# Start-up rework: decay factor from Exp and Ln only, key products and gate strip in halves, reordered opening plan, and a later fifth product in the paired FFN blocks

A Trainium2 kernel in raw Bass for eight cores, reviewed for correctness before it was run.

## The reference

~~~python
import numpy as np
import jax
import jax.numpy as jnp
def _softmax(x, axis=-1):
    return jax.nn.softmax(x, axis=axis)
def _gelu(x):
    return jax.nn.gelu(x, approximate=True)
def _silu(x):
    return jax.nn.silu(x)
def _sigmoid(x):
    return jax.nn.sigmoid(x)
def _layernorm(x, axis=-1, eps=1e-5):
    m = jnp.mean(x, axis=axis, keepdims=True)
    v = jnp.var(x, axis=axis, keepdims=True)
    return (x - m) / jnp.sqrt(v + eps)
def _scatter_add(tgt, idx, src, axis=0):
    return tgt.at[idx].add(src)
def _segment_sum(src, seg, n):
    return jax.ops.segment_sum(src, seg, n)
kernel_name = 'mk_sandwich_d1_jaxref_1024_ee0b01'
def setup_inputs(seed: int = 0):
    np.random.seed(seed)
    _w = jnp.asarray
    def _L0_attn_setup():
        import jax, jax.numpy as jnp
        import numpy as np
        DIM = 1024
        def _circ_conv(x, key):
            D = x.shape[-1]
            return jnp.fft.irfft(jnp.fft.rfft(x, axis=-1) * jnp.fft.rfft(key), n=D, axis=-1)
        def _circ_corr(x, key):
            D = x.shape[-1]
            return jnp.fft.irfft(jnp.fft.rfft(x, axis=-1) * jnp.conj(jnp.fft.rfft(key)), n=D, axis=-1)
        key = jax.random.key(seed)
        k0, k1, k2 = jax.random.split(key, 3)
        B, T, D = (4, 2048, DIM)
        x = jax.random.normal(k0, (B, T, D), dtype=jnp.float32)
        bind_key = jax.random.normal(k1, (D,), dtype=jnp.float32) * 0.02
        unbind_key = jax.random.normal(k2, (D,), dtype=jnp.float32) * 0.02
        gate = jnp.ones((1,), dtype=jnp.float32)
        decay = jnp.asarray(0.9, dtype=jnp.float32)
        return {'x': x, 'bind_key': bind_key, 'unbind_key': unbind_key, 'gate': gate, 'decay': decay}
    _L0_attn_in = _L0_attn_setup()
    def _L0_ffn_setup():
        import jax, jax.numpy as jnp
        import numpy as np
        DIM = 1024
        HIDDEN = 3072
        SCALE = 1.0 / 127.0
        def _dequant(w_int, dtype):
            return w_int.astype(dtype) * jnp.asarray(SCALE, dtype)
        key = jax.random.key(seed)
        k_x, k_g, k_u, k_d = jax.random.split(key, 4)
        x = jax.random.normal(k_x, (4, 2048, DIM), dtype=jnp.float32)
        w_gate = jax.random.randint(k_g, (HIDDEN, DIM), -127, 128, dtype=jnp.int32)
        w_up = jax.random.randint(k_u, (HIDDEN, DIM), -127, 128, dtype=jnp.int32)
        w_down = jax.random.randint(k_d, (DIM, HIDDEN), -127, 128, dtype=jnp.int32)
        return {'x': x, 'w_gate': w_gate, 'w_up': w_up, 'w_down': w_down}
    _L0_ffn_in = _L0_ffn_setup()
    _d = {
        "L0_attn_x": _L0_attn_in["x"],
        "L0_attn_bind_key": _L0_attn_in["bind_key"],
        "L0_attn_unbind_key": _L0_attn_in["unbind_key"],
        "L0_attn_gate": _L0_attn_in["gate"],
        "L0_attn_decay": _L0_attn_in["decay"],
        "L0_ffn_w_gate": _L0_ffn_in["w_gate"],
        "L0_ffn_w_up": _L0_ffn_in["w_up"],
        "L0_ffn_w_down": _L0_ffn_in["w_down"],
    }
    _x0 = _d["L0_attn_x"]
    _d["L0_attn_x"] = jax.random.normal(jax.random.fold_in(jax.random.key(seed), 1), (8, 2048, 1024), dtype=_x0.dtype)
    del _x0
    return _d
def reference(L0_attn_x, L0_attn_bind_key, L0_attn_unbind_key, L0_attn_gate, L0_attn_decay, L0_ffn_w_gate, L0_ffn_w_up, L0_ffn_w_down):
    def _L0_attn_ref(x, bind_key, unbind_key, gate, decay):
        import jax, jax.numpy as jnp
        import numpy as np
        DIM = 1024
        def _circ_conv(x, key):
            D = x.shape[-1]
            return jnp.fft.irfft(jnp.fft.rfft(x, axis=-1) * jnp.fft.rfft(key), n=D, axis=-1)
        def _circ_corr(x, key):
            D = x.shape[-1]
            return jnp.fft.irfft(jnp.fft.rfft(x, axis=-1) * jnp.conj(jnp.fft.rfft(key)), n=D, axis=-1)
        B, T, D = x.shape
        bound = _circ_conv(x, bind_key)
        d = jax.nn.sigmoid(decay)
        pos = jnp.arange(T, dtype=x.dtype)
        diff = pos[:, None] - pos[None, :]
        causal = diff >= 0
        decay_matrix = jnp.where(causal, d ** jnp.maximum(diff, 0.0), 0.0)
        hologram = jnp.einsum('ts,bsd->btd', decay_matrix, bound)
        retrieved = _circ_corr(hologram, unbind_key)
        return x + gate * retrieved
    def _L0_ffn_ref(x, w_gate, w_up, w_down):
        import jax, jax.numpy as jnp
        import numpy as np
        DIM = 1024
        HIDDEN = 3072
        SCALE = 1.0 / 127.0
        def _dequant(w_int, dtype):
            return w_int.astype(dtype) * jnp.asarray(SCALE, dtype)
        wg = _dequant(w_gate, x.dtype)
        wu = _dequant(w_up, x.dtype)
        wd = _dequant(w_down, x.dtype)
        gate = jnp.einsum('bsd,hd->bsh', x, wg)
        up = jnp.einsum('bsd,hd->bsh', x, wu)
        h = jax.nn.silu(gate) * up
        return jnp.einsum('bsh,dh->bsd', h, wd)
    x = L0_attn_x
    x = x + _layernorm(_L0_attn_ref(_layernorm(x, axis=-1), L0_attn_bind_key, L0_attn_unbind_key, L0_attn_gate, L0_attn_decay), axis=-1)
    x = x + _layernorm(_L0_ffn_ref(_layernorm(x, axis=-1), L0_ffn_w_gate, L0_ffn_w_up, L0_ffn_w_down), axis=-1)
    return x
~~~

## The kernel before

This version passed the check below.

~~~python
import itertools
import numpy as np
from contextlib import ExitStack
import concourse.bass as bass
import concourse.mybir as mybir
from concourse.bass_utils import run_bass_kernel_spmd
F32 = mybir.dt.float32
F16 = mybir.dt.float16
BF16 = mybir.dt.bfloat16
I32 = mybir.dt.int32
AF = mybir.ActivationFunctionType
ALU = mybir.AluOpType
TN = 16
ND = 8
NH = 24
NSLOT = 4
EPS = 1e-5
INV_D = 1.0 / 1024.0
INV127 = 1.0 / 127.0
class Prog:
    def __init__(self, nc, es):
        self.nc, self.es = nc, es
        self.q = {k: [] for k in ("tensor", "vector", "scalar", "gpsimd", "sync")}
        self.sem, self.val, self.seen = {}, {}, {}
        for k in ("tensor", "vector", "scalar", "gpsimd"):
            self.new_sem(k)
    def new_sem(self, name):
        self.sem[name] = self.es.enter_context(self.nc.semaphore("s_" + name))
        self.val[name] = 0
    def wait(self, eng, *toks):
        for tok in toks:
            if tok is None:
                continue
            if isinstance(tok, list):
                self.wait(eng, *tok)
                continue
            name, v = tok
            if self.seen.get((eng, name), 0) >= v:
                continue
            self.seen[(eng, name)] = v
            self.q[eng].append(lambda e, s=self.sem[name], v=v: e.wait_ge(s, v))
    def put(self, eng, fn, *toks, sig=True):
        self.wait(eng, *toks)
        if not sig:
            self.q[eng].append(fn)
            return None
        self.val[eng] += 1
        self.q[eng].append(lambda e, f=fn, s=self.sem[eng]: f(e).then_inc(s, 1))
        return (eng, self.val[eng])
    def dma(self, eng, out, in_, name, *toks):
        if name not in self.sem:
            self.new_sem(name)
        self.wait(eng, *toks)
        self.val[name] += 16
        self.q[eng].append(lambda e, o=out, i=in_, s=self.sem[name]: e.dma_start(out=o, in_=i).then_inc(s, 16))
        return (name, self.val[name])
def build_nc():
    nc = bass.Bass("TRN2", target_bir_lowering=False)
    xin = nc.dram_tensor("xin", [TN, 128, 1024], F32, kind="ExternalInput")
    hki = nc.dram_tensor("hki", [128, 789], F32, kind="ExternalInput")
    csti = nc.dram_tensor("csti", [128, 256], F16, kind="ExternalInput")
    csei = nc.dram_tensor("csei", [128, 384], F16, kind="ExternalInput")
    cspi = nc.dram_tensor("cspi", [128, 512], F16, kind="ExternalInput")
    idni = nc.dram_tensor("idni", [128, 128], F16, kind="ExternalInput")
    scai = nc.dram_tensor("scai", [128, 2], F32, kind="ExternalInput")
    wgu = nc.dram_tensor("wgu", [NH, 128, 2048], I32, kind="ExternalInput")
    wdt = nc.dram_tensor("wdt", [128, NH * 1024], I32, kind="ExternalInput")
    out = nc.dram_tensor("out", [TN, 128, 1024], F32, kind="ExternalOutput")
    es = ExitStack()
    P = Prog(nc, es)
    top = [16512]
    def at(name, cols, dt, nbytes, off=None):
        if off is None:
            off = top[0]
            top[0] += (nbytes + 31) // 32 * 32
        return nc.alloc_sbuf_tensor_at(name, [128, cols], dt, offset=off), off
    X, XOFF = [], []
    for t in range(TN):
        h, o = at(f"x{t}", 1024, F32, 4096)
        X.append(h)
        XOFF.append(o)
    X2T, _ = at("x2t", 8192, F16, 16384)
    H, HOFF = [], []
    for e in range(NH):
        h, o = at(f"h{e}", 1024, F16, 2048)
        H.append(h)
        HOFF.append(o)
    WD, _ = at("wd", NH * 1024, F16, NH * 2048)
    WGU, WOFF = [], []
    for i in range(3):
        wt, o = at(f"wgu{i}", 2048, F16, 4096)
        WGU.append(wt)
        WOFF.append(o)
    V, VOFF = [], []
    for i in range(2):
        h, o = at(f"v{i}", 1024, F32, 4096)
        V.append(h)
        VOFF.append(o)
    X2S, X2SOFF = at("x2s", 1024, F16, 2048)
    SIL = [at(f"sil{i}", 512, F16, 1024)[0] for i in range(2)]
    G, GOFF = at("g", 1408, BF16, 2816)
    PW, _ = at("pw", 512, F32, 2048)
    L, _ = at("l", 512, F16, 1024)
    IDN, _ = at("idn", 128, F16, 256)
    STA, _ = at("sta", 12 * 8, F32, 48 * 8)
    MV, _ = at("mv", 2 * TN, F32, 8 * TN)
    col = lambda n, w=TN: at(n, w, F32, 4 * w)[0]
    SCA, SIG, LND, S8 = col("sca", 2), col("sig", 1), col("lnd", 1), col("s8", 8)
    Z, NHF = col("z", 1), col("nhf", 1)
    R1, NB1 = col("r1"), col("nb1")
    SV, SQV, R2, NC2 = col("sv"), col("sqv"), col("r2"), col("nc2")
    SX, SQX, R3, NB3 = col("sx"), col("sqx"), col("r3"), col("nb3")
    MA, TA, MB, TB, GF = col("ma"), col("ta"), col("mb"), col("tb"), col("gf")
    assert top[0] <= 229368, top[0]
    LF, _ = at("lf", 512, F32, 2048, HOFF[0])
    CST, _ = at("cst", 256, F16, 512, HOFF[1])
    CSE, _ = at("cse", 384, F16, 768, HOFF[1] + 512)
    HKF, _ = at("hkf", 789, F32, 3156, HOFF[2])
    WARM, _ = at("warm", 512, BF16, 1024, HOFF[5])
    HK, _ = at("hk", 789, BF16, 1578, HOFF[8])
    CSP, _ = at("csp", 512, F16, 1024, HOFF[9])
    WGU.append(at("wgu3", 2048, F16, 4096, HOFF[12])[0])
    XH = [[at(f"xh{c}_{i}", 1024, F16, 2048, HOFF[b + i])[0] for i in range(4)] for c, b in enumerate((20, 12, 20, 20))]
    ZT = [at(f"zt{c}", 4096, BF16, 8192, HOFF[b])[0] for c, b in enumerate((16, 8, 16, 16))]
    JNK = [at(f"jnk{i}", 1024, BF16, 2048, HOFF[6 + i])[0] for i in range(2)]
    JNK.append(at("jnk2", 1024, BF16, 2048, X2SOFF)[0])
    X2S1, _ = at("x2s1", 1024, F16, 2048, HOFF[4])
    WP = [[at(f"wp{i}{j}", 2048, F16, 4096, o)[0] for j, o in enumerate(oo)]
          for i, oo in enumerate(((XOFF[0], XOFF[1]), (XOFF[2], XOFF[3]), (XOFF[7], HOFF[22])))]
    WPH, _ = at("wph", 8192, F16, 16384, HOFF[16])
    WS = [[at(f"ws{i}{j}", 1536, F16, 3072, XOFF[4] + 6144 * i + 3072 * j)[0] for j in range(2)] for i in range(2)]
    HB = H[0:22] + [at(f"hb{i}", 1024, F16, 2048, XOFF[2] + 2048 * i)[0] for i in range(2)]
    T2, T3, T4 = WGU[0], WGU[1], WGU[2]
    U1 = [at(f"u1{j}", 512, F32, 2048, o)[0] for j, o in enumerate((GOFF, VOFF[0]))]
    U2 = [at(f"u2{j}", 512, F32, 2048, o)[0] for j, o in enumerate((GOFF + 2048, VOFF[0] + 2048))]
    U3 = [at(f"u3{j}", 512, F32, 2048, o)[0] for j, o in enumerate((X2SOFF, VOFF[1]))]
    SILP = SIL + [at(f"silp{i}", 512, F16, 1024, VOFF[1] + 2048 + 1024 * i)[0] for i in range(2)]
    ps = lambda n, cols, dt: es.enter_context(nc.psum_tensor(n, [128, cols], dt))
    PA, PB, PC = ps("pa", 1024, F32), ps("pb", 1024, F32), ps("pc", 1024, F32)
    PS = ps("psc", 512, F32)
    PT = ps("pt", 1024, F16)
    ld_sca = P.dma("scalar", SCA[:], scai[:, :], "sca")
    ld_cst = P.dma("scalar", CST[:], csti[:, :], "cst")
    ld_x = []
    for t in range(TN):
        ld_x.append(P.dma("sync", X[t][:], xin[t, :, :], f"x{t}",
                          ld_x[t - 5] if t >= 5 else (ld_x[0] if t == 2 else None)))
        if t == 0:
            ld_hk = P.dma("sync", HKF[:], hki[:, :], "hk")
        if t == 1:
            ld_cse = P.dma("sync", CSE[:], csei[:, :], "cse")
        if t == 3:
            ld_csp = P.dma("sync", CSP[:], cspi[:, :], "csp")
            ld_idn = P.dma("sync", IDN[:], idni[:, :], "idn")
    ms_w = P.put("vector", lambda e: e.memset(WARM[:], 0.0))
    ms_nh = P.put("gpsimd", lambda e: e.memset(NHF[:], -0.5))
    ms_z = P.put("vector", lambda e: e.memset(Z[:], 0.0))
    free = {n: None for n in ("pa0", "pa1", "pb0", "pb1", "pc", "ps", "pt")}
    def warm(n):
        for i in range(n):
            free["pb0"] = P.put("tensor", lambda e: e.matmul(
                PB[:, 0:512], WARM[:, 0:128], WARM[:], start=True, stop=True), ms_w, sig=(i == n - 1))
    t = P.put("scalar", lambda e: e.activation(SIG[:], SCA[:, 0:1], AF.Sigmoid, bias=Z[:], scale=1.0), ld_sca, ms_z)
    t = P.put("vector", lambda e: e.tensor_scalar(SIG[:], SIG[:], 1e-18, None, ALU.max), t)
    t = P.put("scalar", lambda e: e.activation(LND[:], SIG[:], AF.Ln, bias=Z[:], scale=1.0), t)
    tk_lf = P.put("scalar", lambda e: e.activation(LF[:, 0:128], CST[:, 0:128], AF.Exp, bias=Z[:], scale=LND[:]), t, ld_cst)
    def key_cast():
        tk["hk"] = P.put("vector", lambda e: e.tensor_copy(HK[:], HKF[:]), ld_hk)
    def key_products():
        for fc in range(2):
            for a in range(ND):
                tk["pg"] = P.put("tensor", lambda e, fc=fc, a=a: e.matmul(
                    PC[:, 512 * fc:512 * fc + 512], HK[:, 135 * fc + a:135 * fc + a + 128],
                    HK[:, 270 + a:270 + a + 512], start=(a == 0), stop=(a == ND - 1)),
                    tk["hk"], sig=(a == ND - 1))
    tk = {}
    warm(28)
    st = [None] * TN
    ln1 = [None] * TN
    xh = [None] * TN
    scan = [[None] * ND for _ in range(4)]
    zt = [[None] * ND for _ in range(4)]
    s8 = [None] * 4
    retr = [None] * TN
    vv = [None] * TN
    sq = [None] * TN
    lna = [None] * TN
    x1 = [None] * TN
    c2 = [None] * TN
    sqx = [None] * TN
    ln2 = [None] * TN
    x2 = [None] * TN
    x2t = [None] * TN
    evt = [None] * TN
    def ln_stats(t):
        P.put("vector", lambda e: e.bn_stats(STA[:, 12 * (t % 8):12 * (t % 8) + 6], X[t][:, 0:512]), ld_x[t], sig=False)
        a = P.put("vector", lambda e: e.bn_stats(STA[:, 12 * (t % 8) + 6:12 * (t % 8) + 12], X[t][:, 512:1024]))
        st[t] = P.put("vector", lambda e: e.bn_aggr(MV[:, 2 * t:2 * t + 2], STA[:, 12 * (t % 8):12 * (t % 8) + 12]), a)
    def ts(dst, src, s1, s2, op0, op1, *toks):
        return P.put("gpsimd", lambda e: e.tensor_scalar(dst, src, s1, s2, op0, op1), *toks)
    def rpow(dst, src, s1, s2, op0, op1, *toks):
        a = ts(dst, src, s1, s2, op0, op1, *toks)
        return P.put("gpsimd", lambda e: e.tensor_tensor(dst, dst, NHF[:], ALU.pow), ms_nh, a)
    def ln1_small(t):
        c = slice(t, t + 1)
        a = rpow(R1[:, c], MV[:, 2 * t + 1:2 * t + 2], EPS, 1.0, ALU.add, ALU.mult, st[t])
        ln1[t] = ts(NB1[:, c], MV[:, 2 * t:2 * t + 1], R1[:, c], -1.0, ALU.mult, ALU.mult, a)
    def xhat(t, eng="gpsimd"):
        ch, i = t // 4, t % 4
        old = scan[0] if ch == 2 else (scan[2] if ch == 3 else None)
        if eng == "scalar":
            xh[t] = P.put("scalar", lambda e: e.activation(
                XH[ch][i][:], X[t][:], AF.Identity, bias=NB1[:, t:t + 1], scale=R1[:, t:t + 1]), ln1[t], old)
        else:
            xh[t] = P.put("gpsimd", lambda e: e.tensor_scalar(
                XH[ch][i][:], X[t][:], R1[:, t:t + 1], NB1[:, t:t + 1], ALU.mult, ALU.add), ln1[t], old)
    def xhat_half(half, eng):
        lo, hi = 512 * half, 512 * half + 512
        if eng == "scalar":
            tok = P.put("scalar", lambda e: e.activation(
                XH[0][0][:, lo:hi], X[0][:, lo:hi], AF.Identity, bias=NB1[:, 0:1], scale=R1[:, 0:1]), ln1[0])
        else:
            tok = P.put("gpsimd", lambda e: e.tensor_scalar(
                XH[0][0][:, lo:hi], X[0][:, lo:hi], R1[:, 0:1], NB1[:, 0:1], ALU.mult, ALU.add), ln1[0])
        xh[0] = [xh[0], tok]
    def scan_mm(ch, d, bank, key):
        for sg in range(4):
            scan[ch][d] = P.put("tensor", lambda e, sg=sg: e.matmul(
                bank[:, 128 * sg:512], XH[ch][sg][:, 128 * d:128 * d + 128], L[:, 0:512 - 128 * sg],
                start=(sg == 0), stop=(sg == 3), skip_group_check=True),
                tk["l"], tk["l2"], xh[4 * ch + sg], free[key], sig=(sg == 3))
    def scan_ev(ch, d, bank, key):
        dst = ZT[ch][:, 512 * d:512 * d + 512]
        old = retr[3] if ch == 2 else (retr[11] if ch == 3 else None)
        zt[ch][d] = P.put("vector", lambda e: e.scalar_tensor_tensor(
            dst, PW[:], S8[:, d:d + 1], bank[:], ALU.mult, ALU.add), scan[ch][d], tk["pw"], s8[ch - 1], old)
        free[key] = zt[ch][d]
        if None not in zt[ch] and ch < 3:
            s8_op(ch, zt[ch])
    def s8_op(ch, toks):
        s8[ch] = P.put("vector", lambda e: e.tensor_copy(
            S8[:].rearrange("p (d o) -> p d o", o=1),
            ZT[ch][:].rearrange("p (d t) -> p d t", d=ND)[:, :, 511:512]), toks)
    z0 = {}
    def scan_first():
        for d in range(ND):
            z0["mm"] = P.put("tensor", lambda e, d=d: e.matmul(
                PA[:, 128 * d:128 * d + 128], XH[0][0][:, 128 * d:128 * d + 128], L[:, 0:128],
                start=True, stop=True), tk["l"], xh[0], sig=(d == ND - 1))
    def zero_ev(half, eng):
        dst = ZT[0][:].rearrange("p (d t) -> p d t", d=ND)[:, 4 * half:4 * half + 4, 0:128]
        src = PA[:].rearrange("p (d t) -> p d t", d=ND)[:, 4 * half:4 * half + 4, :]
        if eng == "scalar":
            tok = P.put("scalar", lambda e: e.activation(dst, src, AF.Identity, bias=0.0, scale=1.0), z0["mm"])
        else:
            tok = P.put("vector", lambda e: e.tensor_copy(dst, src), z0["mm"])
        free[f"pa{half}"] = z0[half] = tok
    def scan_next(d):
        bank, key = SR[d % 5]
        for sg in range(4):
            lo, off = (0, 128) if sg == 0 else (128 * sg - 128, 0)
            scan[0][d] = P.put("tensor", lambda e, sg=sg, lo=lo, off=off: e.matmul(
                bank[:, lo:384], XH[0][sg][:, 128 * d:128 * d + 128], L[:, off:off + 384 - lo],
                start=(sg == 0), stop=(sg == 3), skip_group_check=True),
                tk["l"], tk["l2"], xh[sg], free[key], sig=(sg == 3))
    def next_ev(d, eng):
        bank, key = SR[d % 5]
        dst = ZT[0][:, 512 * d + 128:512 * d + 512]
        if eng == "scalar":
            zt[0][d] = P.put("scalar", lambda e: e.activation(dst, bank[:, 0:384], AF.Identity, bias=0.0, scale=1.0), scan[0][d])
        else:
            zt[0][d] = P.put("vector", lambda e: e.tensor_copy(dst, bank[:, 0:384]), scan[0][d])
        free[key] = zt[0][d]
    def retr_mm(t, fc, pair, keys):
        ch, i = t // 4, t % 4
        for a in range(ND):
            off = (512 * fc - 128 * a) % 1024
            retr[t] = P.put("tensor", lambda e, a=a, off=off: e.matmul(
                pair[:, 512 * fc:512 * fc + 512], ZT[ch][:, 512 * a + 128 * i:512 * a + 128 * i + 128],
                G[:, off:off + 512], start=(a == 0), stop=(a == ND - 1)),
                z0[a // 4] if t == 0 else zt[ch][a], tk['g'], [free[k] for k in keys], sig=(a == ND - 1))
    def v_op(t, pair, keys):
        vv[t] = P.put("vector", lambda e: e.scalar_tensor_tensor(
            V[t % 2][:], X[t][:], R1[:, t:t + 1], pair[:], ALU.mult, ALU.add, accum_out=SV[:, t:t + 1]),
            retr[t], ln1[t], x1[t - 2] if t >= 2 else None)
        for k in keys:
            free[k] = vv[t]
    jtok = [None, None, None]
    jseq = []
    def junk(t):
        i = len(jseq) % 2 if t < 8 else 2
        jseq.append(i)
        return i, JNK[i]
    def sq_op(t):
        i, jnk = junk(t)
        jtok[i] = sq[t] = P.put("scalar", lambda e: e.activation(
            jnk[:], V[t % 2][:], AF.Square, bias=NB1[:, t:t + 1], scale=1.0, accum_out=SQV[:, t:t + 1]),
            vv[t], ln1[t], x2t[6] if t >= 8 else None, jtok[i])
    def lna_pre(t):
        c = slice(t, t + 1)
        a = ts(MA[:, c], SV[:, c], INV_D, NB1[:, c], ALU.mult, ALU.add, vv[t])
        lna[t] = ts(TA[:, c], MA[:, c], MA[:, c], EPS, ALU.mult, ALU.subtract, a)
    def lna_post(t):
        c = slice(t, t + 1)
        lna[t] = rpow(R2[:, c], SQV[:, c], INV_D, TA[:, c], ALU.mult, ALU.subtract, lna[t], sq[t])
    def x1_op(t):
        x1[t] = P.put("vector", lambda e: e.scalar_tensor_tensor(
            X[t][:], V[t % 2][:], R2[:, t:t + 1], X[t][:], ALU.mult, ALU.add, accum_out=SX[:, t:t + 1]),
            lna[t], sq[t])
    def sqx_op(t):
        i, jnk = junk(t)
        jtok[i] = sqx[t] = P.put("scalar", lambda e: e.activation(
            jnk[:], X[t][:], AF.Square, bias=MV[:, 2 * t:2 * t + 1], scale=-1.0, accum_out=SQX[:, t:t + 1]), x1[t], jtok[i])
    def ln2_pre(t):
        c = slice(t, t + 1)
        a = ts(MB[:, c], SX[:, c], INV_D, MV[:, 2 * t:2 * t + 1], ALU.mult, ALU.subtract, x1[t])
        ln2[t] = ts(TB[:, c], MB[:, c], MB[:, c], EPS, ALU.mult, ALU.subtract, a)
    def ln2_post(t):
        c = slice(t, t + 1)
        a = rpow(R3[:, c], SQX[:, c], INV_D, TB[:, c], ALU.mult, ALU.subtract, ln2[t], sqx[t])
        ln2[t] = ts(NB3[:, c], SX[:, c], -INV_D, R3[:, c], ALU.mult, ALU.mult, a)
    def c2_small(t):
        c = slice(t, t + 1)
        c2[t] = ts(NC2[:, c], SV[:, c], INV_D, R2[:, c], ALU.mult, ALU.mult, lna[t])
    ORD2 = (8, 12, 9, 13, 10, 14, 11, 15)
    def x2_buf(t):
        return X2S1 if (t < 8 and t % 2 == 1) else X2S
    def x2_op(t):
        if t < 8:
            old = x2t[t - 2] if t >= 2 else None
        else:
            i = ORD2.index(t)
            old = x2t[ORD2[i - 1]] if i else sqx[15]
        x2[t] = P.put("scalar", lambda e: e.activation(
            x2_buf(t)[:], X[t][:], AF.Identity, bias=NB3[:, t:t + 1], scale=R3[:, t:t + 1]), ln2[t], old)
    def x2t_mm(t):
        for d in range(ND):
            x2t[t] = P.put("tensor", lambda e, d=d: e.transpose(
                PT[:, 128 * d:128 * d + 128], x2_buf(t)[:, 128 * d:128 * d + 128], IDN[:]),
                x2[t], ld_idn, free["pt"], sig=(d == ND - 1))
    def evt_op(t, eng, *toks):
        dst = X2T[:].rearrange("p (d t) -> p d t", d=ND)[:, :, 128 * (t % 8):128 * (t % 8) + 128]
        src = PT[:].rearrange("p (d t) -> p d t", d=ND)
        if eng == "scalar":
            evt[t] = P.put("scalar", lambda e: e.activation(dst, src, AF.Identity, bias=0.0, scale=1.0), x2t[t], *toks)
        else:
            evt[t] = P.put("vector", lambda e: e.tensor_copy(dst, src), x2t[t], *toks)
        free["pt"] = evt[t]
    def wslot(e):
        return (0, 1, 2, 3)[e % 4] if e < 12 else e % 3
    wload = {}
    wprev = {}
    last = {}
    for e in range(NH):
        wprev[e] = last.get(wslot(e))
        last[wslot(e)] = e
    upend = {}
    def load_w(e, *toks):
        i = wslot(e)
        wload[e] = P.dma("gpsimd", WGU[i][:], wgu[e, :, :], f"wg{i}", upend.get(wprev[e]), *toks)
    wd_tok = []
    def load_wd(i):
        wd_tok.append(P.dma("gpsimd", WD[:, 4096 * i:4096 * i + 4096], wdt[:, 4096 * i:4096 * i + 4096], f"wd{i}"))
    silt = [None, None]
    ht = {}
    dn_end = {}
    gu_end = {}
    def gu_bank(n):
        return ((PA, "pa0", "pa1"), (PB, "pb0", "pb1"))[n % 2]
    def gu_mm(n, e, c, half):
        s = wslot(e)
        ten, k0, k1 = gu_bank(n)
        ev = [evt[4 * c + i] for i in range(4)]
        for d in range(ND):
            tok = P.put("tensor", lambda e_, d=d: e_.matmul(
                ten[:, 512 * half:512 * half + 512], WGU[s][:, 1024 * half + 128 * d:1024 * half + 128 * d + 128],
                X2T[:, 1024 * d + 512 * c:1024 * d + 512 * c + 512], start=(d == 0), stop=(d == ND - 1)),
                wload[e], ev, free[(k0, k1)[half]], sig=(d == ND - 1))
        upend[e] = gu_end[(n, half)] = tok
    def silu_op(n):
        ten, k0, _ = gu_bank(n)
        free[k0] = silt[n % 2] = P.put("scalar", lambda e_: e_.activation(
            SIL[n % 2][:], ten[:, 0:512], AF.Silu, bias=Z[:], scale=INV127), gu_end[(n, 0)], silt[n % 2])
    def h_op(n, e, c):
        ten, _, k1 = gu_bank(n)
        ht[(0, e, c)] = silt[n % 2] = free[k1] = P.put("vector", lambda e_: e_.scalar_tensor_tensor(
            H[e][:, 512 * c:512 * c + 512], SIL[n % 2][:], INV127 * INV127, ten[:, 512:1024], ALU.mult, ALU.mult),
            silt[n % 2], gu_end[(n, 1)])
    def products(n, e, c, half):
        gu_mm(n, e, c, half)
        if half == 0:
            silu_op(n)
        else:
            h_op(n, e, c)
    def order():
        for c in range(2):
            for e in range(NSLOT):
                yield e, c
        for e in range(NSLOT, NH):
            for c in range(2):
                yield e, c
    SR = [(PA[:, 0:512], "pa0"), (PA[:, 512:1024], "pa1"), (PS[:], "ps"), (PB[:, 0:512], "pb0"), (PB[:, 512:1024], "pb1")]
    RP = [(PC, ["pc"]), (PB, ["pb0", "pb1"])]
    PLAN = """
    st0 ln0 hc0 gm0 lm0 xz1:P xz0:A st1 le0 ln1 st2 sf0 gs0 st3 ln2 pw0 zf1:A gb0 ln3 zf0:D xh2:A st4 ra0
    xh1:A xh3:P st5 ln4 sn0 sn2 en0:D sn1 ln5 en2:A st7 sn5 en1:A sn7 xh4:A sn3 xh5:P sn4 en3:D en5:A sn6
    en4:D rb0 ln7 en6:A st6 en7:A ra1 xh7:A s80 vv0 ln6 st8 rb1 lp0 sq0 xh6:A ra2 la0 vv1 xo0 rb2 lp1 sq1
    wl1 wl0 sx0 sm2 vv2 la1 sm0 sm1 wl2 xo1 ra3 sq2 mp0 lt0 em1 rb3 em2 lp2 em0 xt0 sm5 la2 vv3 sm3 sx1 sm4
    tr0 lp3 em4 ev0:A em3 mp1 xo2 sq3 lt1 sm6 sm7 em6 la3 xt1 em7 mp2 em5 sx2 ra5 lt2 xo3 rb5 tr1 ev1:D mp3
    sx3 ra4 vv5 xt2 lt3 st10 rb4 sq5 lp5 xt3 ra7 la5 vv4 wl3 xo5 tr2 lp4 sq4 ra6 ev2:D sx5 la4 rb6 mp5 xo4
    lt5 tr3 rb7 sx4 ev3:D mp4 vv6 xt5 ga0 lt4 vv7 sq6 up0 st11 lp7 xt4 lp6 ga1 st9 sq7 la6 si0 tr4 xo6 la7
    up1 xo7 mp6 sx6 ga2 ev4:D sx7 lt6 hh0 tr5 up2 ev5:D mp7 xt6 lt7 si1 tr6 cc0 ga3 ev6:D xt7 hh1 si2 tr7
    ln11 up3 hh2 ev7:A si3 xh11:P ga4 hh3 ln10 up4 si4 ga5 wl4 hh4 ln8 ln9 up5 si5 ga6 wl5 hh5 xh8:P xh9:A up6 si6 ga7
    wl6 hh6 up7 si7 wl7 hh7 xh10:P
    """
    def const(name, tok):
        tk[name] = tok
    def gate_strip():
        tk["g0"] = free["pc"] = P.put("scalar", lambda e: e.activation(
            G[:, 0:1024], PC[:], AF.Identity, bias=0.0, scale=SCA[:, 1:2]), tk["pg"])
    slots8 = list(itertools.islice(order(), 8))
    ops = {
        "st": lambda t, g: ln_stats(t),
        "ln": lambda t, g: ln1_small(t),
        "xh": lambda t, g: xhat(t, g),
        "xz": lambda t, g: xhat_half(t, g),
        "hc": lambda t, g: key_cast(),
        "gm": lambda t, g: (key_products(), warm(6)),
        "gs": lambda t, g: gate_strip(),
        "gb": lambda t, g: const("g", P.put("vector", lambda e: e.tensor_copy(G[:, 1024:1408], G[:, 0:384]), tk["g0"])),
        "lm": lambda t, g: const("l", P.put("vector", lambda e: e.tensor_tensor(
            L[:, 0:128], LF[:, 0:128], CST[:, 128:256], ALU.mult), tk_lf)),
        "le": lambda t, g: const("l2", P.put("scalar", lambda e: e.activation(
            L[:, 128:512], CSE[:], AF.Exp, bias=Z[:], scale=LND[:]), ld_cse)),
        "pw": lambda t, g: const("pw", P.put("scalar", lambda e: e.activation(
            PW[:], CSP[:], AF.Exp, bias=Z[:], scale=LND[:]), ld_csp)),
        "sf": lambda t, g: scan_first(),
        "zf": lambda t, g: zero_ev(t, g),
        "sn": lambda d, g: scan_next(d),
        "en": lambda d, g: next_ev(d, g),
        "s8": lambda t, g: s8_op(0, zt[0]),
        "sm": lambda d, g: scan_mm(1, d, *SR[d % 3]),
        "em": lambda d, g: scan_ev(1, d, *SR[d % 3]),
        "ra": lambda t, g: retr_mm(t, 0, *RP[t % 2]),
        "rb": lambda t, g: retr_mm(t, 1, *RP[t % 2]),
        "vv": lambda t, g: v_op(t, *RP[t % 2]),
        "sq": lambda t, g: sq_op(t),
        "lp": lambda t, g: lna_pre(t),
        "la": lambda t, g: lna_post(t),
        "xo": lambda t, g: x1_op(t),
        "sx": lambda t, g: sqx_op(t),
        "mp": lambda t, g: ln2_pre(t),
        "lt": lambda t, g: ln2_post(t),
        "xt": lambda t, g: x2_op(t),
        "tr": lambda t, g: x2t_mm(t),
        "ev": lambda t, g: evt_op(t, g),
        "cc": lambda t, g: [c2_small(i) for i in range(8)],
        "wl": lambda e, g: load_w(e, scan[1] if e == 3 else None),
        "ga": lambda n, g: gu_mm(n, *slots8[n], 0),
        "up": lambda n, g: gu_mm(n, *slots8[n], 1),
        "si": lambda n, g: silu_op(n),
        "hh": lambda n, g: h_op(n, *slots8[n]),
    }
    ENG = {"D": "vector", "A": "scalar", "P": "gpsimd", "": None}
    for word in PLAN.split():
        word, _, g = word.partition(":")
        ops[word[:2]](int(word[2:]), ENG[g])
    work = {}
    def put_at(n, half, fn):
        work.setdefault((n, half), []).append(fn)
    SB = [(PC[:, 0:512], "pc"), (PC[:, 512:1024], "pc1"), (PS[:], "ps")]
    free["pc1"] = free["pc"]
    def scan_item(ch, d):
        b, key = SB[d % 3]
        scan_mm(ch, d, b, key)
        scan_ev(ch, d, b, key)
    def retr_item(t, fc):
        retr_mm(t, fc, PC, ["pc", "pc1"])
        if fc == 1:
            v_op(t, PC, ["pc", "pc1"])
            sq_op(t)
            lna_pre(t)
            lna_post(t)
    n = 8
    for ch in (2, 3):
        for d in range(ND):
            put_at(n + d // 2, d % 2, lambda ch=ch, d=d: scan_item(ch, d))
        n += 4
        for t in range(4 * ch, 4 * ch + 4):
            put_at(n, 1, lambda t=t: retr_item(t, 0))
            put_at(n + 1, 1, lambda t=t: retr_item(t, 1))
            put_at(n + 2, 1, lambda t=t: x1_op(t))
            put_at(n + 3, 0, lambda t=t: (sqx_op(t), ln2_pre(t), ln2_post(t), c2_small(t)))
            n += 2
    for t in range(12, 16):
        put_at(13 + (t - 12), 0, lambda t=t: (ln_stats(t), ln1_small(t), xhat(t)))
    def after(e, c):
        if c == 1:
            for f in range(NSLOT, NH):
                if wprev[f] == e and f not in wload:
                    load_w(f)
            if e in (3, 6, 9, 12, 15, 18):
                load_wd(len(wd_tok))
    for n, (e, c) in enumerate(order()):
        for half in range(2):
            if n >= 8:
                products(n, e, c, half)
            if half == 1:
                after(e, c)
            for fn in work.pop((n, half), []):
                fn()
    dnp = [(PC, ["pc", "pc1"]), (PA, ["pa0", "pa1"]), (PB, ["pb0", "pb1"])]
    fin = [None] * TN
    obuf = [None, None]
    store = []
    def down(hf, tl):
        t = 8 * hf + tl
        pair, keys = dnp[tl % 3]
        c = tl // 4
        ends = []
        for fc in range(2):
            for e in range(NH):
                tok = P.put("tensor", lambda e_, fc=fc, e=e: e_.matmul(
                    pair[:, 512 * fc:512 * fc + 512], (H, HB)[hf][e][:, 128 * tl:128 * tl + 128],
                    WD[:, 1024 * e + 512 * fc:1024 * e + 512 * fc + 512], start=(e == 0), stop=(e == NH - 1)),
                    ht[(hf, e, c)], wd_tok[e // 4], [free[k] for k in keys], sig=(e == NH - 1))
            ends.append(tok)
            if hf == 0 and fc == 0:
                x2t_mm(ORD2[tl])
                evt_op(ORD2[tl], "scalar", dn_start)
                if tl % 2 == 1:
                    token_sums(tl // 2)
        dn_end[(hf, tl)] = ends[1]
        P.put("vector", lambda e: e.bn_stats(STA[:, 12 * (t % 8):12 * (t % 8) + 6], pair[:, 0:512]), ends[0], sig=False)
        a = P.put("vector", lambda e: e.bn_stats(STA[:, 12 * (t % 8) + 6:12 * (t % 8) + 12], pair[:, 512:1024]), ends[1])
        a = P.put("vector", lambda e: e.bn_aggr(MV[:, 2 * t:2 * t + 2], STA[:, 12 * (t % 8):12 * (t % 8) + 12]), a)
        s = slice(t, t + 1)
        b = rpow(R1[:, s], MV[:, 2 * t + 1:2 * t + 2], EPS, 1.0, ALU.add, ALU.mult, a)
        g = ts(GF[:, s], MV[:, 2 * t:2 * t + 1], R1[:, s], NC2[:, s], ALU.mult, ALU.add, b, c2[t])
        o = V[tl % 2]
        for lo, hi in (((0, 512), (512, 1024)) if t == TN - 1 else ((0, 1024),)):
            y = P.put("scalar", lambda e, lo=lo, hi=hi: e.activation(
                o[:, lo:hi], pair[:, lo:hi], AF.Identity, bias=0.0, scale=R1[:, s]), b, obuf[tl % 2])
            fin[t] = P.put("vector", lambda e, lo=lo, hi=hi: e.scalar_tensor_tensor(
                X[t][:, lo:hi], o[:, lo:hi], GF[:, s], X[t][:, lo:hi], ALU.subtract, ALU.add), y, g)
            store.append(P.dma("sync", out[t, :, lo:hi], X[t][:, lo:hi], f"st{t}_{lo}", fin[t]))
        for k in keys:
            free[k] = y
        obuf[tl % 2] = fin[t]
    tsum = [None] * 4
    def token_sums(i):
        x2t3 = X2T[:].rearrange("p (d t) -> p d t", d=ND)
        blk = lambda r, c: x2t3[:, 4 * r:4 * r + 4, 512 * c + 128 * i:512 * c + 128 * i + 128]
        tv = lambda T: T[:].rearrange("p (d t) -> p d t", d=4)[:, :, 128 * i:128 * i + 128]
        sub = lambda dst, a, b, *toks: P.put("vector", lambda e: e.tensor_tensor(dst, a, b, ALU.subtract), *toks)
        t3 = sub(tv(T3), blk(1, 1), blk(0, 1), evt[8 + i], evt[12 + i], dn_start)
        t1 = sub(blk(0, 1), blk(0, 1), blk(0, 0), t3)
        t2 = sub(tv(T2), blk(1, 1), blk(0, 1), t1)
        tsum[i] = sub(tv(T4), blk(1, 0), tv(T2), t2)
    wpair = {}
    pend = {}
    ssum = {}
    def load_pair(k, *toks):
        for j in range(2):
            if k == 2:
                dst = WPH[:].rearrange("p (b c) -> p b c", c=1024)[:, 4 * j:4 * j + 4, 0:512]
                src = wgu[2 * k + j, :, :].rearrange("p (b c) -> p b c", c=512)
            else:
                dst, src = WP[k % 3][j][:], wgu[2 * k + j, :, :]
            wpair[(k, j)] = P.dma("gpsimd", dst, src, f"wp{k % 3}{j}", pend.get(k - 3), *toks)
    def wcol(k, j, col, n):
        if k == 2:
            o = 1024 * (4 * j + col // 512) + col % 512
            return WPH[:, o:o + n]
        return WP[k % 3][j][:, col:col + n]
    def weight_sums(k, *toks):
        tt = lambda dst, a, b, op, *tk_: P.put("gpsimd", lambda e: e.tensor_tensor(dst, a, b, op), *tk_)
        for m in range(2):
            S = WS[k % 2][m]
            a11, a12 = (wcol(k, 0, 1024 * m + 512 * i, 512) for i in range(2))
            a21, a22 = (wcol(k, 1, 1024 * m + 512 * i, 512) for i in range(2))
            s1 = tt(S[:, 0:512], a21, a22, ALU.add, wpair[(k, 0)], wpair[(k, 1)], pend.get(k - 2), *toks)
            s2 = tt(S[:, 512:1024], S[:, 0:512], a11, ALU.subtract, s1)
            s3 = tt(a21, a11, a21, ALU.subtract, s1)
            ssum[(k, m)] = [s3, tt(S[:, 1024:1536], a12, S[:, 512:1024], ALU.subtract, s2)]
    BK = {"pa0": PA[:, 0:512], "pa1": PA[:, 512:1024], "pb0": PB[:, 0:512], "pb1": PB[:, 512:1024],
          "pc": PC[:, 0:512], "pc1": PC[:, 512:1024], "ps": PS[:]}
    ring = ["pb0", "pb1", "ps", "pc", "pc1", "pa0", "pa1"]
    silp = [None] * 4
    use = {}
    UPS = INV127 * INV127
    def block(k, m, p, key, first, fin_):
        S = WS[k % 2][m]
        raw = {1: (0, 0), 2: (0, 512), 4: (1, 512), 7: (1, 0)}.get(p)
        col = {5: 0, 6: 512, 3: 1024}.get(p)
        mv = {1: (X2T, 1024, 0), 2: (X2T, 1024, 4096), 3: (X2T, 1024, 4608), 4: (T4, 512, 0), 5: (X2T, 1024, 512),
              6: (T2, 512, 0), 7: (T3, 512, 0)}[p]
        need = [wpair[(k, 0)], wpair[(k, 1)], evt[8:12] if p in (1, 2) else (evt[12:16] if p == 3 else tsum),
                ssum[(k, m)] if p in (3, 5, 6, 7) else None]
        for d in range(4):
            w = S[:, col + 128 * d:col + 128 * d + 128] if raw is None else wcol(k, raw[0], 1024 * m + raw[1] + 128 * d, 128)
            tok = P.put("tensor", lambda e, d=d, w=w: e.matmul(
                BK[key], w, mv[0][:, mv[1] * d + mv[2]:mv[1] * d + mv[2] + 512], start=(first and d == 0),
                stop=(fin_ and d == 3), skip_group_check=True), need, free[key], sig=(d == 3))
        return tok
    def part(name, m, dst, bank, src, *toks):
        return P.put("vector", lambda e: e.scalar_tensor_tensor(
            dst[:], BK[bank], (1.0, UPS)[m], src[:], ALU.mult, ALU.add), *toks)
    def copy1(m, bank, tok):
        return P.put("scalar", lambda e: e.activation(
            U1[m][:], BK[bank], AF.Identity, bias=0.0, scale=(1.0, UPS)[m]), tok, use.get(("u1", m)))
    def silu_part(i, src, tok):
        silp[i] = P.put("scalar", lambda e: e.activation(
            SILP[i][:], src, AF.Silu, bias=Z[:], scale=INV127), tok, use.get(("sil", i)))
        return silp[i]
    late = []
    def h_part(i, k, r, c, src, tok):
        ht[(1, 2 * k + r, c)] = use[("sil", i)] = P.put("vector", lambda e: e.tensor_tensor(
            HB[2 * k + r][:, 512 * c:512 * c + 512], SILP[i][:], src[:], ALU.mult),
            silp[i], tok, dn_end[(0, 4 * c + 3)], pend.get(k - 1))
        return ht[(1, 2 * k + r, c)]
    def pair(k):
        a, b, c = [None, None], [None, None], [None, None]
        p1, p6, p5, u1, u2, u3 = ([None, None] for _ in range(6))
        c22, c12, c21 = ([None, None] for _ in range(3))
        for m in range(2):
            a[m], b[m], c[m] = ring.pop(0), ring.pop(0), ring.pop(0)
            p1[m] = block(k, m, 1, a[m], True, False)
            u1[m] = copy1(m, a[m], p1[m])
            p6[m] = block(k, m, 6, b[m], True, False)
            u2[m] = part("u2", m, U2[m], b[m], U1[m], p6[m], u1[m], use.get(("u2", m)))
            p5[m] = block(k, m, 5, c[m], True, False)
            if m == 0:
                while late:
                    late.pop(0)()
        free[a[0]] = u1[0]
        p = block(k, 0, 2, a[0], False, True)
        free[a[0]] = silu_part(0, BK[a[0]], p)
        free[b[0]] = u2[0]
        p = block(k, 0, 7, b[0], False, False)
        u3[0] = part("u3", 0, U3[0], b[0], U1[0], p, use.get(("u3", 0)))
        free[b[0]] = u3[0]
        c22[0] = part("c22", 0, U3[0], c[0], U3[0], p5[0], u3[0])
        free[c[0]] = c22[0]
        use[("u3", 0)] = silu_part(1, U3[0][:], c22[0])
        free[a[1]] = u1[1]
        p2 = block(k, 1, 2, a[1], False, True)
        free[b[1]] = u2[1]
        p = block(k, 1, 7, b[1], False, False)
        u3[1] = part("u3", 1, U3[1], b[1], U1[1], p, use.get(("u3", 1)))
        free[b[1]] = u3[1]
        c22[1] = part("c22", 1, U3[1], c[1], U3[1], p5[1], u3[1])
        free[c[1]] = c22[1]
        ht[(1, 2 * k, 0)] = use[("sil", 0)] = free[a[1]] = P.put("vector", lambda e: e.scalar_tensor_tensor(
            HB[2 * k][:, 0:512], SILP[0][:], UPS, BK[a[1]], ALU.mult, ALU.mult),
            silp[0], p2, dn_end[(0, 3)], pend.get(k - 1))
        for m in range(2):
            p3 = block(k, m, 3, c[m], False, True)
            c12[m] = part("c12", m, U2[m], c[m], U2[m], p3, u2[m])
            free[c[m]] = c12[m]
            p4 = block(k, m, 4, b[m], False, True)
            c21[m] = part("c21", m, U1[m], b[m], U1[m], p4, u3[m])
            free[b[m]] = c21[m]
            if m == 0:
                use[("u2", 0)] = silu_part(2, U2[0][:], c12[0])
                use[("u1", 0)] = silu_part(3, U1[0][:], c21[0])
        pend[k] = p4
        ring.extend([a[0], a[1], c[0], b[0], c[1], b[1]])
        def rest():
            use[("u1", 1)] = h_part(3, k, 1, 0, U1[1], c21[1])
            use[("u2", 1)] = h_part(2, k, 0, 1, U2[1], c12[1])
            use[("u3", 1)] = h_part(1, k, 1, 1, U3[1], c22[1])
        late.append(rest)
    dn_start = upend[NH - 1]
    x2_op(ORD2[0])
    for tl in range(8):
        down(0, tl)
        if tl < 7:
            x2_op(ORD2[tl + 1])
        if tl in (3, 4):
            load_pair(tl - 3, store[2 * tl - 6], store[2 * tl - 5])
        if tl == 5:
            load_pair(2, dn_end[(0, 3)])
        if tl == 6:
            weight_sums(0, store[4], store[5])
    for m in range(2):
        use[("u1", m)], use[("u2", m)], use[("u3", m)] = (x2t[15], x2t[15], x2t[15]) if m == 0 else (fin[6], fin[6], fin[7])
        use[("sil", 2 + m)] = fin[7]
    for k in range(NH // 2):
        if k == 0:
            weight_sums(1, store[5], store[6])
        pair(k)
        if k + 3 < NH // 2:
            load_pair(k + 3, [dn_end[(0, 7)], store[7]] if k + 3 == 5 else None)
        if k + 2 < NH // 2:
            weight_sums(k + 2)
    late.pop(0)()
    obuf[0] = [use[("u1", 1)], use[("u2", 1)]]
    obuf[1] = use[("u3", 1)]
    for tl in range(8):
        down(1, tl)
    P.wait("sync", store)
    with nc.Block() as block:
        @block.sync
        def _(e):
            for f in P.q["sync"]:
                f(e)
        @block.gpsimd
        def _(e):
            for f in P.q["gpsimd"]:
                f(e)
        @block.vector
        def _(e):
            for f in P.q["vector"]:
                f(e)
        @block.scalar
        def _(e):
            for f in P.q["scalar"]:
                f(e)
        @block.tensor
        def _(e):
            for f in P.q["tensor"]:
                f(e)
    es.close()
    return nc
def kernel(L0_attn_x, L0_attn_bind_key, L0_attn_unbind_key, L0_attn_gate, L0_attn_decay,
           L0_ffn_w_gate, L0_ffn_w_up, L0_ffn_w_down):
    x = np.ascontiguousarray(np.asarray(L0_attn_x), dtype=np.float32)
    b = np.asarray(L0_attn_bind_key)
    u = np.asarray(L0_attn_unbind_key)
    gate = np.asarray(L0_attn_gate).reshape(1)
    decay = np.asarray(L0_attn_decay).reshape(())
    wg = np.asarray(L0_ffn_w_gate)
    wu = np.asarray(L0_ffn_w_up)
    wd = np.asarray(L0_ffn_w_down)
    q = np.arange(128)[:, None]
    n = np.arange(135)[None, :]
    hki = np.ascontiguousarray(np.concatenate(
        [u[(8 * q + n) % 1024], u[(8 * q + n + 512) % 1024], b[(8 * q + np.arange(519)[None, :]) % 1024]], axis=1))
    jj = np.arange(512)[None, :]
    csti = np.ascontiguousarray(np.concatenate(
        [np.maximum(jj - q, 0)[:, :128], jj[:, :128] >= q], axis=1).astype(np.float16))
    csei = np.ascontiguousarray((jj - q)[:, 128:].astype(np.float16))
    cspi = np.ascontiguousarray(np.broadcast_to(jj + 1, (128, 512)).astype(np.float16))
    idni = np.eye(128, dtype=np.float16)
    scai = np.ascontiguousarray(np.concatenate(
        [np.broadcast_to(decay, (128, 1)), np.broadcast_to(gate, (128, 1))], axis=1).astype(np.float32))
    wgt = wg.reshape(NH, 128, ND, 128).transpose(0, 3, 2, 1).reshape(NH, 128, 1024)
    wut = wu.reshape(NH, 128, ND, 128).transpose(0, 3, 2, 1).reshape(NH, 128, 1024)
    wgu_h = np.ascontiguousarray(np.concatenate([wgt, wut], axis=2))
    wdt = np.ascontiguousarray(wd.T.reshape(NH, 128, 1024).transpose(1, 0, 2).reshape(128, NH * 1024))
    nc = build_nc()
    in_maps = []
    for c in range(8):
        in_maps.append(dict(
            xin=x[c].reshape(TN, 128, 1024), hki=hki, csti=csti, csei=csei, cspi=cspi, idni=idni, scai=scai,
            wgu=wgu_h, wdt=wdt,
        ))
    res = run_bass_kernel_spmd(nc, in_maps, core_ids=list(range(8)))
    return np.stack([res.results[c]["out"].reshape(2048, 1024) for c in range(8)], axis=0)
~~~

## The change

The change shortens the kernel's opening. The decay logarithm is now ln(1 + exp(-decay)) with negated exponent tables, so Sigmoid is no longer used there, and an early Exp on a constant starts the activation work before the decay value arrives. Key products and their gated evacuation are split into two 512-column halves, so the first scan can run between them and the extra warm-up matmuls go away. In the paired FFN stage, the second half's product 5 is issued later so that the tensor engine reaches work that frees banks sooner.

~~~diff
--- before.py
+++ after.py
@@ -159,21 +159,23 @@
     def warm(n):
         for i in range(n):
             free["pb0"] = P.put("tensor", lambda e: e.matmul(
                 PB[:, 0:512], WARM[:, 0:128], WARM[:], start=True, stop=True), ms_w, sig=(i == n - 1))
-    t = P.put("scalar", lambda e: e.activation(SIG[:], SCA[:, 0:1], AF.Sigmoid, bias=Z[:], scale=1.0), ld_sca, ms_z)
-    t = P.put("vector", lambda e: e.tensor_scalar(SIG[:], SIG[:], 1e-18, None, ALU.max), t)
-    t = P.put("scalar", lambda e: e.activation(LND[:], SIG[:], AF.Ln, bias=Z[:], scale=1.0), t)
-    tk_lf = P.put("scalar", lambda e: e.activation(LF[:, 0:128], CST[:, 0:128], AF.Exp, bias=Z[:], scale=LND[:]), t, ld_cst)
+    def decay_chain():
+        P.put("scalar", lambda e: e.activation(SIG[:], NHF[:], AF.Exp, bias=0.0, scale=1.0), ms_nh)
+        t = P.put("gpsimd", lambda e: e.tensor_scalar(LND[:], SCA[:, 0:1], -41.446532, -1.0, ALU.max, ALU.mult), ld_sca)
+        t = P.put("scalar", lambda e: e.activation(SIG[:], LND[:], AF.Exp, bias=0.0, scale=1.0), t)
+        t = P.put("scalar", lambda e: e.activation(LND[:], SIG[:], AF.Ln, bias=1.0, scale=1.0), t)
+        tk["lf"] = P.put("scalar", lambda e: e.activation(
+            LF[:, 0:128], CST[:, 0:128], AF.Exp, bias=0.0, scale=LND[:]), t, ld_cst)
     def key_cast():
         tk["hk"] = P.put("vector", lambda e: e.tensor_copy(HK[:], HKF[:]), ld_hk)
-    def key_products():
-        for fc in range(2):
-            for a in range(ND):
-                tk["pg"] = P.put("tensor", lambda e, fc=fc, a=a: e.matmul(
-                    PC[:, 512 * fc:512 * fc + 512], HK[:, 135 * fc + a:135 * fc + a + 128],
-                    HK[:, 270 + a:270 + a + 512], start=(a == 0), stop=(a == ND - 1)),
-                    tk["hk"], sig=(a == ND - 1))
+    def key_products(fc):
+        for a in range(ND):
+            tk[f"pg{fc}"] = P.put("tensor", lambda e, a=a: e.matmul(
+                PC[:, 512 * fc:512 * fc + 512], HK[:, 135 * fc + a:135 * fc + a + 128],
+                HK[:, 270 + a:270 + a + 512], start=(a == 0), stop=(a == ND - 1)),
+                tk["hk"], sig=(a == ND - 1))
     tk = {}
     warm(28)
     st = [None] * TN
     ln1 = [None] * TN
@@ -277,9 +279,9 @@
             off = (512 * fc - 128 * a) % 1024
             retr[t] = P.put("tensor", lambda e, a=a, off=off: e.matmul(
                 pair[:, 512 * fc:512 * fc + 512], ZT[ch][:, 512 * a + 128 * i:512 * a + 128 * i + 128],
                 G[:, off:off + 512], start=(a == 0), stop=(a == ND - 1)),
-                z0[a // 4] if t == 0 else zt[ch][a], tk['g'], [free[k] for k in keys], sig=(a == ND - 1))
+                z0[a // 4] if t == 0 else zt[ch][a], tk['gr'], tk['g1'], [free[k] for k in keys], sig=(a == ND - 1))
     def v_op(t, pair, keys):
         vv[t] = P.put("vector", lambda e: e.scalar_tensor_tensor(
             V[t % 2][:], X[t][:], R1[:, t:t + 1], pair[:], ALU.mult, ALU.add, accum_out=SV[:, t:t + 1]),
             retr[t], ln1[t], x1[t - 2] if t >= 2 else None)
@@ -401,10 +403,10 @@
                 yield e, c
     SR = [(PA[:, 0:512], "pa0"), (PA[:, 512:1024], "pa1"), (PS[:], "ps"), (PB[:, 0:512], "pb0"), (PB[:, 512:1024], "pb1")]
     RP = [(PC, ["pc"]), (PB, ["pb0", "pb1"])]
     PLAN = """
-    st0 ln0 hc0 gm0 lm0 xz1:P xz0:A st1 le0 ln1 st2 sf0 gs0 st3 ln2 pw0 zf1:A gb0 ln3 zf0:D xh2:A st4 ra0
-    xh1:A xh3:P st5 ln4 sn0 sn2 en0:D sn1 ln5 en2:A st7 sn5 en1:A sn7 xh4:A sn3 xh5:P sn4 en3:D en5:A sn6
+    dc0 st0 ln0 hc0 gm0 lm0 xz1:P xz0:A st1 sf0 gm1 gs0 ln1 zf1:A zf0:D gb0 le0 xh1:P st2 gs1 ln2 xh2:A st3
+    ra0 ln3 pw0 xh3:P st4 st5 ln4 sn0 sn2 en0:D sn1 ln5 en2:A st7 sn5 en1:A sn7 xh4:A sn3 xh5:P sn4 en3:D en5:A sn6
     en4:D rb0 ln7 en6:A st6 en7:A ra1 xh7:A s80 vv0 ln6 st8 rb1 lp0 sq0 xh6:A ra2 la0 vv1 xo0 rb2 lp1 sq1
     wl1 wl0 sx0 sm2 vv2 la1 sm0 sm1 wl2 xo1 ra3 sq2 mp0 lt0 em1 rb3 em2 lp2 em0 xt0 sm5 la2 vv3 sm3 sx1 sm4
     tr0 lp3 em4 ev0:A em3 mp1 xo2 sq3 lt1 sm6 sm7 em6 la3 xt1 em7 mp2 em5 sx2 ra5 lt2 xo3 rb5 tr1 ev1:D mp3
     sx3 ra4 vv5 xt2 lt3 st10 rb4 sq5 lp5 xt3 ra7 la5 vv4 wl3 xo5 tr2 lp4 sq4 ra6 ev2:D sx5 la4 rb6 mp5 xo4
@@ -414,27 +416,31 @@
     wl6 hh6 up7 si7 wl7 hh7 xh10:P
     """
     def const(name, tok):
         tk[name] = tok
-    def gate_strip():
-        tk["g0"] = free["pc"] = P.put("scalar", lambda e: e.activation(
-            G[:, 0:1024], PC[:], AF.Identity, bias=0.0, scale=SCA[:, 1:2]), tk["pg"])
+    def gate_strip(fc):
+        tk[f"g{fc}"] = P.put("scalar", lambda e: e.activation(
+            G[:, 512 * fc:512 * fc + 512], PC[:, 512 * fc:512 * fc + 512], AF.Identity, bias=0.0, scale=SCA[:, 1:2]),
+            tk[f"pg{fc}"])
+        if fc == 1:
+            free["pc"] = tk["g1"]
     slots8 = list(itertools.islice(order(), 8))
     ops = {
         "st": lambda t, g: ln_stats(t),
         "ln": lambda t, g: ln1_small(t),
         "xh": lambda t, g: xhat(t, g),
         "xz": lambda t, g: xhat_half(t, g),
         "hc": lambda t, g: key_cast(),
-        "gm": lambda t, g: (key_products(), warm(6)),
-        "gs": lambda t, g: gate_strip(),
-        "gb": lambda t, g: const("g", P.put("vector", lambda e: e.tensor_copy(G[:, 1024:1408], G[:, 0:384]), tk["g0"])),
+        "gm": lambda t, g: key_products(t),
+        "dc": lambda t, g: decay_chain(),
+        "gs": lambda t, g: gate_strip(t),
+        "gb": lambda t, g: const("gr", P.put("vector", lambda e: e.tensor_copy(G[:, 1024:1408], G[:, 0:384]), tk["g0"])),
         "lm": lambda t, g: const("l", P.put("vector", lambda e: e.tensor_tensor(
-            L[:, 0:128], LF[:, 0:128], CST[:, 128:256], ALU.mult), tk_lf)),
+            L[:, 0:128], LF[:, 0:128], CST[:, 128:256], ALU.mult), tk["lf"])),
         "le": lambda t, g: const("l2", P.put("scalar", lambda e: e.activation(
-            L[:, 128:512], CSE[:], AF.Exp, bias=Z[:], scale=LND[:]), ld_cse)),
+            L[:, 128:512], CSE[:], AF.Exp, bias=0.0, scale=LND[:]), ld_cse)),
         "pw": lambda t, g: const("pw", P.put("scalar", lambda e: e.activation(
-            PW[:], CSP[:], AF.Exp, bias=Z[:], scale=LND[:]), ld_csp)),
+            PW[:], CSP[:], AF.Exp, bias=0.0, scale=LND[:]), ld_csp)),
         "sf": lambda t, g: scan_first(),
         "zf": lambda t, g: zero_ev(t, g),
         "sn": lambda d, g: scan_next(d),
         "en": lambda d, g: next_ev(d, g),
@@ -628,10 +634,10 @@
             p1[m] = block(k, m, 1, a[m], True, False)
             u1[m] = copy1(m, a[m], p1[m])
             p6[m] = block(k, m, 6, b[m], True, False)
             u2[m] = part("u2", m, U2[m], b[m], U1[m], p6[m], u1[m], use.get(("u2", m)))
-            p5[m] = block(k, m, 5, c[m], True, False)
             if m == 0:
+                p5[0] = block(k, 0, 5, c[0], True, False)
                 while late:
                     late.pop(0)()
         free[a[0]] = u1[0]
         p = block(k, 0, 2, a[0], False, True)
@@ -642,8 +648,9 @@
         free[b[0]] = u3[0]
         c22[0] = part("c22", 0, U3[0], c[0], U3[0], p5[0], u3[0])
         free[c[0]] = c22[0]
         use[("u3", 0)] = silu_part(1, U3[0][:], c22[0])
+        p5[1] = block(k, 1, 5, c[1], True, False)
         free[a[1]] = u1[1]
         p2 = block(k, 1, 2, a[1], False, True)
         free[b[1]] = u2[1]
         p = block(k, 1, 7, b[1], False, False)
@@ -738,11 +745,11 @@
     hki = np.ascontiguousarray(np.concatenate(
         [u[(8 * q + n) % 1024], u[(8 * q + n + 512) % 1024], b[(8 * q + np.arange(519)[None, :]) % 1024]], axis=1))
     jj = np.arange(512)[None, :]
     csti = np.ascontiguousarray(np.concatenate(
-        [np.maximum(jj - q, 0)[:, :128], jj[:, :128] >= q], axis=1).astype(np.float16))
-    csei = np.ascontiguousarray((jj - q)[:, 128:].astype(np.float16))
-    cspi = np.ascontiguousarray(np.broadcast_to(jj + 1, (128, 512)).astype(np.float16))
+        [-np.maximum(jj - q, 0)[:, :128], jj[:, :128] >= q], axis=1).astype(np.float16))
+    csei = np.ascontiguousarray((q - jj)[:, 128:].astype(np.float16))
+    cspi = np.ascontiguousarray(np.broadcast_to(-jj - 1, (128, 512)).astype(np.float16))
     idni = np.eye(128, dtype=np.float16)
     scai = np.ascontiguousarray(np.concatenate(
         [np.broadcast_to(decay, (128, 1)), np.broadcast_to(gate, (128, 1))], axis=1).astype(np.float32))
     wgt = wg.reshape(NH, 128, ND, 128).transpose(0, 3, 2, 1).reshape(NH, 128, 1024)
~~~

## The check

The check is the build for the chip, then a run in the instruction-level simulator with its race detector on. The run must end, and the outputs must be finite and agree with the reference within bounds. The ways it can end:

A. it passes
B. a data race: two accesses to the same memory (SBUF, PSUM or DRAM) that nothing orders, a PSUM bank conflict among them
C. a semaphore race: a wait that different increments can meet, or an increment or clear that is not ordered with a wait and can change what the wait sees
D. deadlock or hang: instructions wait on each other for ever, whether the build finds the cycle, the simulator stops, or the run times out
E. NaN or inf turns up in an output or on the way
F. wrong values: finite, but they differ from the reference by more than the check allows
G. a read of memory that was never written or still holds another tile's data, or an access out of bounds
H. the build refuses the kernel: no space, an operand or instruction that the hardware rules do not allow, or a check of the builder such as low-precision accumulation
I. the chip stops the program with an error

## The review, before the run

**Decay numerics.** `LND` becomes -max(decay, -41.4), `SIG` becomes exp(-decay), and `LND` becomes ln(1 + SIG). For decay 0.9 this is ln(1.4066) = 0.341, which equals -ln(sigmoid(0.9)). `csti` (first 128 columns), `csei` and `cspi` are all negated. The mask half of `csti` keeps its sign. Every exponent is an integer of at most 512 in magnitude, exact in fp16. Safe.

**Immediate biases.** `bias=0.0` was already used with Identity. `bias=1.0` is new, but it takes the same path. Small build risk.

**Z.** Nothing waits on `ms_z` by name now. The remaining readers are the Silu calls. By then the scalar queue has waited on far later vector counts, for example `vv[t]` in `sq_op`. Safe.

**SCA.** `gate_strip` reads `SCA[:, 1:2]` on scalar. Scalar no longer waits on `ld_sca`, but it waits on the gpsimd op that did. Safe.

**Key products, PC, G.**
- `gs0` reads PC's first bank after `pg0`, while `gm1` writes the second bank.
- `gs1` waits on `pg1`, and `free["pc"]` is the later scalar token, so it covers both reads.
- `gb0` waits on `g0`. `retr_mm` waits on `gr` and `g1`, covering columns 0 to 1407. Its largest slice is 896 + 512 = 1408.

Safe.

**Deadlock in the new plan.**
- Tensor runs gm0, sf0, gm1, ra0.
- Scalar runs the decay chain, xz0, gs0, zf1, le0, gs1, xh2.

Each wait names an operation issued earlier in the plan. No cycle.

**`pair`.** `p5[1]` now follows block 7 of m=0. Its first reader, `c22[1]`, and its accumulating partner, product 3 on `c[1]`, both come later. `free[c[1]]` comes from the previous pair or from `down`. `p4` is still the last tensor op, so `pend[k]` keeps its meaning. Safe.

**SIG: the doubtful place.** The chain opens with `activation(SIG[:], NHF[:], AF.Exp, ...)`, which waits on `ms_nh`. Its completion token (scalar, 1) is discarded.

The next scalar instruction is `activation(SIG[:], LND[:], AF.Exp, ...)`. It writes the same `[128, 1]` bytes and waits only on the gpsimd token `t`. That gpsimd op waits on `ld_sca`, not on scalar. So no chain of semaphores runs from the first write of `SIG` to the second. Only program order on ScalarE separates them.

The first scalar self-wait, scalar >= 2, stands before Ln. It orders Ln after both Exps but comes too late to order the two writes. The discarded Exp result is harmless numerically as long as the second value lands last. The open question is the race detector.

The rest of the code shows how such pairs are treated. `sq_op` and `sqx_op` pass `jtok[i]`, a scalar token waited on by scalar, for junk output that nobody reads. Two junk buffers alternate under those waits. `x2_op(8)` waits on `sqx[15]` only because both write `X2S` from scalar. `v_op` waits on `x1[t - 2]`, and `t1` in `token_sums` waits on `t3`, each on its own engine.

Outside the tensor engine, no unguarded same-engine overlap turned up in the earlier version. A kernel this tuned would hardly pay for those waits if issue order counted as ordering. The Trainium skill's "VectorE: DVE Perf Modes" also says issue order alone does not protect a same-engine read-after-write, though it says nothing of two writes.

The tensor engine's repeated `warm` writes pass without waits, so a general allowance for same-engine writes remains possible. That is the main road to a pass. The repair is a separate scratch column for the early Exp, or its token in the second Exp's wait list.

The two writes of `SIG` deserve the least trust.

A 35, B 56, C 1, D 2, E 1, F 2, G 1, H 2, I 0.

Forecast: B.

## The result

The version failed with a data race.

~~~text
RaceCondition: Single-core race (core 0)
WRITE(sig_100) without proper synchronization with prior op WRITE(sig_100) which is Activation instruction #3, but this WRITE is only synchronized with Activation instructions through #0.
Prior Instruction I-1998 : ACT Activation out=[dt.float32@sig_100_set:[[1, 128], [1, 1]]] in=[dt.float32@nhf_104_set:[[1, 128], [1, 1]], 0, 1, 0] func=ActivationFunctionType.Exp  update:S[s_scalar]++1
Current Instruction I-2000 : ACT Activation out=[dt.float32@sig_100_set:[[1, 128], [1, 1]]] in=[dt.float32@lnd_101_set:[[1, 128], [1, 1]], 0, 1, 0] func=ActivationFunctionType.Exp  update:S[s_scalar]++1
~~~

## The repair

A later version passed the same check. Against the failing version:

~~~diff
--- before.py
+++ after.py
@@ -106,7 +106,7 @@
     MV, _ = at("mv", 2 * TN, F32, 8 * TN)
     col = lambda n, w=TN: at(n, w, F32, 4 * w)[0]
     SCA, SIG, LND, S8 = col("sca", 2), col("sig", 1), col("lnd", 1), col("s8", 8)
-    Z, NHF = col("z", 1), col("nhf", 1)
+    Z, NHF, ONCE = col("z", 1), col("nhf", 1), col("once", 1)
     R1, NB1 = col("r1"), col("nb1")
     SV, SQV, R2, NC2 = col("sv"), col("sqv"), col("r2"), col("nc2")
     SX, SQX, R3, NB3 = col("sx"), col("sqx"), col("r3"), col("nb3")
@@ -161,7 +161,7 @@
             free["pb0"] = P.put("tensor", lambda e: e.matmul(
                 PB[:, 0:512], WARM[:, 0:128], WARM[:], start=True, stop=True), ms_w, sig=(i == n - 1))
     def decay_chain():
-        P.put("scalar", lambda e: e.activation(SIG[:], NHF[:], AF.Exp, bias=0.0, scale=1.0), ms_nh)
+        P.put("scalar", lambda e: e.activation(ONCE[:], NHF[:], AF.Exp, bias=0.0, scale=1.0), ms_nh)
         t = P.put("gpsimd", lambda e: e.tensor_scalar(LND[:], SCA[:, 0:1], -41.446532, -1.0, ALU.max, ALU.mult), ld_sca)
         t = P.put("scalar", lambda e: e.activation(SIG[:], LND[:], AF.Exp, bias=0.0, scale=1.0), t)
         t = P.put("scalar", lambda e: e.activation(LND[:], SIG[:], AF.Ln, bias=1.0, scale=1.0), t)
~~~

## Which parts matter

Each of these was run through the same check:

- only the part of the repair at lines 109 to 109 (from `Z, NHF = col("z", 1), col("nhf", 1)`) of the failing version: failed with a data race, as before

## Why

The fault is in `decay_chain`. Its first line, `activation(SIG[:], NHF[:], AF.Exp, bias=0.0, scale=1.0), ms_nh)`, writes the `[128, 1]` column `SIG`, and its returned token is dropped. Two lines later, `activation(SIG[:], LND[:], AF.Exp, bias=0.0, scale=1.0), t)` writes the same bytes from the same engine.

The tokens can be counted.
- `ms_nh` is the first signalled gpsimd op, so it is (gpsimd, 1). The first Exp waits for it and becomes (scalar, 1).
- `dc0` heads the plan, so the gpsimd `tensor_scalar` into `LND` is (gpsimd, 2). It waits only on `ld_sca`, a DMA semaphore.
- The second Exp waits for (gpsimd, 2) and becomes (scalar, 2).

Nothing on the path DMA, gpsimd, second Exp includes (scalar, 1). The first wait of scalar on its own semaphore stands before the Ln, which receives (scalar, 2). That orders the Ln after the second Exp and comes too late to order the two writes of `SIG`.

The tool reports this pair. The prior op is an Exp from `nhf_104_set` into `sig_100_set`, and the current op is an Exp from `lnd_101_set` into the same column. The message says the second is "only synchronized with Activation instructions through #0", so the first Exp, #3, does not count as awaited. Program order on ScalarE did not count as an ordering here.

The repair has two edits.
- `Z, NHF, ONCE = col("z", 1), col("nhf", 1), col("once", 1)` allocates a separate column. Run alone, this edit failed with a data race as before. It also moves later small columns to higher addresses, which by itself did not remove the race.
- The first Exp now writes `ONCE[:]`. This edit removes the fault. It cannot stand without the allocation, since `ONCE` would be undefined (not run).

Together they cure the pair and do more than quiet the report. The two Exps no longer share an output byte, `ONCE` has one writer and no reader, and `SIG` has a single writer, which the Ln awaits. The early Exp's value was never used, so no result changes.

The rest of the change stayed as it was in the version that passed: the new decay formula, negated tables, split key products, new plan order and moved product 5. None of it had to change for the check to pass.

Passing the first Exp's token to the second Exp as a further wait should also order the writes (not run).

The evidence does not settle the detector's full rule. The `warm` matmuls write `PB[:, 0:512]` repeatedly with no wait between them, and that passes, so the tensor engine or its PSUM writes are treated differently. How the tool arrives at #3 and #0 is not shown either.

## On a chip

Harm on a chip is not shown and looks unlikely: the Trainium skill's PSUM page calls the ScalarE queue strict FIFO, and the second Exp also waits for a gpsimd op that waits for a DMA, which may leave time between the two writes though it does not order them. No page says that two unguarded ScalarE writes to the same SBUF bytes land in order; the same-engine accesses measured as stale on the Trainium skill's "VectorE: DVE Perf Modes" page are reads after writes. If the early write did land last, `SIG` would hold exp(-0.5) = 0.607 in place of exp(-0.9) = 0.407, and the decay would be wrong.

## The review in hindsight

The review named the exact pair and chose the right letter. The step that decided it was to follow the second Exp's wait backwards: "That gpsimd op waits on `ld_sca`, not on scalar." It then found that the first scalar self-wait stands before the Ln and so comes too late.

The open question was whether the checker accepts issue order on one engine. The review inferred a likely answer from the code: `jtok[i]` on junk output that nobody reads, and `x2_op` waiting on `sqx[15]` for `X2S`, are scalar-on-scalar waits that protect only overwritten bytes. The tensor engine's `warm` writes were rightly kept as counter-evidence and held the chance of a pass at 35.

Of the two repairs it proposed, the separate scratch column is the one that later passed. The places it closed as safe were left unchanged in the passing version, and the check found nothing in them.

## What to carry to other kernels

When a priming or warm-up instruction is added, check where its discarded output goes. If the destination is a live buffer, check that its next access, one on the same engine included (outside the tensor engine), has a wait that covers the dropped token or an explicit drain before it, or consider a scratch location of its own for the output. On ScalarE this check did not take issue order as ordering between two writes of one SBUF column, so walk each write's wait list back to see whether it reaches the earlier write's token.
